# A change to a kernel

A Trainium2 kernel in raw Bass. Each change is traced through the code before it is run; then its result is given, and at the end why.

## The inputs

The reference program's inputs, by name, type and shape:

~~~text
x: float32 [50000, 160]
src: int32 [25000]
dst: int32 [25000]
edge_attr_10: float32 [25000, 10]
edge_attr_16: float32 [25000, 16]
edge_attr_4: float32 [25000, 4]
edge_attr_8: float32 [25000, 8]
node_vec1: float32 [50000, 1]
node_vec1_n2: float32 [50000, 1]
node_vec1_n3: float32 [50000, 1]
L0_gnn_W_sc_s: float32 [64, 64]
L0_gnn_W_sc_v: float32 [32, 32]
L0_gnn_W1_s: float32 [64, 64]
L0_gnn_W1_v: float32 [32, 32]
L0_gnn_W2_s: float32 [96, 64]
L0_gnn_W2_v: float32 [96, 32]
L0_gnn_W3: float32 [96, 1]
L0_gnn_fcW1: float32 [8, 64]
L0_gnn_fcW2: float32 [64, 192]
L1_gnn_W_si0: float32 [64, 64]
L1_gnn_W_si1: float32 [32, 32]
L1_gnn_W_l1_0: float32 [64, 64]
L1_gnn_W_l1_1: float32 [32, 32]
L1_gnn_W_l2_00: float32 [64, 64]
L1_gnn_W_l2_10: float32 [32, 64]
L1_gnn_W_l2_01: float32 [64, 32]
L1_gnn_W_l2_11: float32 [32, 32]
L1_gnn_W_fc1: float32 [10, 100]
L1_gnn_W_fc2: float32 [100, 192]
L2_gnn_Wfc1: float32 [16, 64]
L2_gnn_Wfc2: float32 [64, 192]
L2_gnn_Wsc0: float32 [64, 64]
L2_gnn_Wsc1: float32 [32, 32]
L2_gnn_Wl1_0: float32 [64, 64]
L2_gnn_Wl1_1: float32 [32, 32]
L2_gnn_Wl2_s: float32 [96, 64]
L2_gnn_Wl2_v: float32 [96, 32]
L2_gnn_Wa: float32 [96, 1]
L3_gnn_Ws_sc_a: float32 [64, 64]
L3_gnn_Wv_sc_a: float32 [32, 32]
L3_gnn_Ws_sc_c: float32 [64, 64]
L3_gnn_Wv_sc_c: float32 [32, 32]
L3_gnn_Ws_l1_a: float32 [64, 64]
L3_gnn_Wv_l1_a: float32 [32, 32]
L3_gnn_Ws_l1_c: float32 [64, 64]
L3_gnn_Wv_l1_c: float32 [32, 32]
L3_gnn_W_fc1: float32 [10, 100]
L3_gnn_W_fc2: float32 [100, 192]
L3_gnn_Ws_l2_a: float32 [96, 96]
L3_gnn_Wv_l2_a: float32 [96, 96]
L3_gnn_Ws_l2_c: float32 [96, 96]
L3_gnn_Wv_l2_c: float32 [96, 96]
L3_gnn_Ws_l3: float32 [96, 64]
L3_gnn_Wv_l3: float32 [96, 32]
~~~

## The kernel

This version passes the check below. Parts that the changes do not touch are left out, as marked.

~~~python
import numpy as np
import concourse.bass as bass
from concourse import mybir
from contextlib import ExitStack
N_NODES, N_EDGES = 50000, 25000
S, V = 64, 32
F = S + 3 * V
XW = F + 4
CH = 128
P = 128
BT = 4
NBLK = 100
NP = NBLK * BT * P
NPAIR = 98
NT = 2 * NPAIR
EP = NT * P
EA = 38
RING = 8
TRING = 4
LRING = 32
HELD = (1, 2)
SCATTER_LAG = 8
OWN_GATES = 32
SQRT_LAG = [2, 2, 2, 3]
APPLY_LAG = [4, 3, 3, 4]
STORE_LAG = [5, 4, 4, 5]
A_LEAD = [5, 2, 2, 2]
QUAD = 4
NRING = 8
X_EARLY = 4
OUT_LAG = 7
XGR = 4
AW = 2 + F
AW3 = 2 * F
MW = 32
SRC_AT, Y_AT, DST_AT = 14, 18, 26
MF = 96
MC = 4 * MF
# ... lines 39 to 41 left out
XC = 4 + 2 * F + 4 + 2 * 30
EA_AT = 2 * F + 8
W1C = 2 * F
SCC = BT * F + S
FAR = 262144.0
R3 = float(1.0 / np.sqrt(3.0))
C_S, C_X = float(np.sin(np.pi / 8.0)), float(np.cos(np.pi / 8.0))
EPS = 1e-5
SORT_COLS = 784
ZN, ZRUNS = 2592, 25
Z_FIRST, Z_OPEN, Z_PER_PAIR = 9, 4, 3
TWO_PI_HI = 6.28125
TWO_PI_LO = float(2 * np.pi - 6.28125)
GUESS = float(0x5f3759df)
ROUND = 12582912.0
r = lambda n: float(1.0 / np.sqrt(float(n)))
LAYERS = [
# ... lines 59 to 67 left out
NAMES = [
# ... lines 69 to 79 left out
PACKED = [L["hid"] == 64 for L in LAYERS]
FC1C = [P if PACKED[l] else 2 * P for l in range(4)]
FC2C = [384 if PACKED[l] else 192 for l in range(4)]
WAT, WCOLS = [], 0
# ... lines 84 to 90 left out
SC_ALL = sum(SCC * m["groups"] for m in LAYERS)
L2_AT, W2_AT, SMALL = 0, 480, 480 + 3 * W2C
V_BLOCKS = [(0, MF, 0, 32), (1, 0, 32, MF), (2, 64, 0, 64), (3, 0, 64, MF), (4, 32, 0, MF)]
def laid_out(w):
# ... lines 95 to 132 left out
    return main, small, self_rows
def back(k, turn, lag, ring=RING):
    return (k - lag) % ring, turn + (k - lag) // ring
def steps(eng, first, last, steady, body, ring=RING):
    lo, hi = steady
    for q in range(first, lo):
        body(q, q % ring, q // ring)
    if hi > lo:
        with eng.Fori(0, (hi - lo) // ring) as i:
            for k in range(ring):
                body(i * ring + (lo + k), k, i + lo // ring)
    for q in range(hi, last):
        body(q, q % ring, q // ring)
def within(q, lo, hi):
    return lo <= q < hi if isinstance(q, int) else True
def wait(eng, sem, value):
    if isinstance(value, int) and value <= 0:
        return
    eng.wait_ge(sem, value)
def alone(eng, passed):
    eng.sem_inc(passed, 1)
def build(nc, nodes, front, back_rows, gate_rows, pairs, first4, eattr, main, small, self_rows, mark_rows, out):
    f32, i32, bf16 = mybir.dt.float32, mybir.dt.int32, mybir.dt.bfloat16
    ALU, ACT, AX = mybir.AluOpType, mybir.ActivationFunctionType, mybir.AxisListType
    ctx = ExitStack()
    with ctx:
        def sb(name, shape, dt=f32):
            return ctx.enter_context(nc.sbuf_tensor(name, shape, dt))
        def sem(name):
            return ctx.enter_context(nc.semaphore(name))
        def sems(name, n):
            return [sem(f"{name}{i}") for i in range(n)]
        xtab = [nodes] + [nc.dram_tensor(f"x_after_{l}", (NP, F), f32, kind="Internal").ap() for l in range(3)]
        agg = nc.dram_tensor("aggregates", (NP, AW), f32, kind="Internal").ap()
        rec_pairs = nc.dram_tensor("sorted_pairs", (EP, 2), i32, kind="Internal").ap()
        rec_attr = nc.dram_tensor("sorted_attr", (EP, EA), f32, kind="Internal").ap()
        rec_first4 = nc.dram_tensor("sorted_first4", (EP, 4), f32, kind="Internal").ap()
        flag_row = nc.dram_tensor("run_flags", (1, EP), bf16, kind="Internal").ap()
        dst_row0 = nc.dram_tensor("given_dst", (1, EP), f32, kind="Internal").ap()
        wide = sb("wide", [P, EP])
        flags_all = wide[:, 0:EP // 2].bitcast(bf16)
        meta_all = sb("meta_all", [P, NPAIR, MW])
        dst_index = sb("dst_index", [P, NPAIR, 2], i32)
        needed = sb("needed", [1, NBLK], i32)
        held = wide[:, EP // 2:EP // 2 + LRING * 2 * AW].rearrange("p (r t c) -> p r t c", r=LRING, t=2)
        dst_marks = sb("dst_marks", [P, NPAIR, 2, 4])
        dst_count = sb("dst_count", [P, NPAIR, 2])
        ident = sb("ident", [P, P])
        ones = sb("ones", [P, 1])
        eps = sb("eps", [P, 1])
        half_pi = sb("half_pi", [P, 1])
        weights = sb("weights", [P, WCOLS])
        gate_all = sb("gate_all", [P, NBLK * BT * 3])
        sc_cols = sb("sc_cols", [P, 2 * SCC])
        sc = [sc_cols[:, 0:SCC * L["groups"]] for L in LAYERS]
        fc1, fc2, w1 = ([weights[:, WAT[l][key]:WAT[l][key] + n(l)] for l in range(4)] for key, n in (
            ('fc1', lambda l: FC1C[l]), ('fc2', lambda l: FC2C[l]), ('w1', lambda l: W1C * LAYERS[l]["groups"])))
        aw = [AW, AW, AW, AW3]
        w2 = [sb(f"w2_{l}", [P, W2C if l < 3 else W2C3]) for l in range(4)]
        meta = sb("meta", [P, RING, MW])
        xg = sb("xg", [P, XGR, XC])
        nT = sb("nT", [P, 2, 5 * P])
        xT = nT[:, :, 0:3 * P]
        msg = sb("msg", [P, 2, 2, 4, MF])
        dprod = sb("dprod", [P, 2, 3, 32])
        arena = sb("arena", [P, NRING * BT * (F + AW)])
        o1, o2, o3, o4 = 512, 512 + 4 * 384, 512 + 4 * 384 + 4 * F, 512 + 4 * 384 + 4 * F + 2 * 3 * 2 * P
        hT = arena[:, 0:o1].rearrange("p (b c) -> p b c", b=2)
        wy = arena[:, o1:o2].rearrange("p (b t h c) -> p b t h c", b=2, t=2, h=4)
        fsum = arena[:, o2:o3].rearrange("p (b t c) -> p b t c", b=2, t=2)
        aggT = arena[:, o3:o4].rearrange("p (b h e) -> p b h e", b=2, h=3)
        tot = arena[:, o4:o4 + TRING * 2 * (2 + AW3)].rearrange("p (r t c) -> p r t c", r=TRING, t=2)
        n1 = NRING * BT * AW
        n2 = n1 + NRING * BT * F
        an = arena[:, 0:n1].rearrange("p (r t c) -> p r t c", r=NRING, t=BT)
        xn = arena[:, n1:n2].rearrange("p (r c) -> p r c", r=NRING)
        place = lambda k: (k + NRING - X_EARLY) % NRING
        assert o4 + TRING * 2 * (2 + AW3) <= n1 + place(0) * BT * F
        second = wide[:, EP // 2:EP // 2 + XGR * BT * F].rearrange("p (r t c) -> p r t c", r=XGR, t=BT)
        attr = sb("attr", [P, NRING, BT, 3])
# ... lines 213 to 221 left out
        of_extra = sb("of_extra", [P, 2])
        def part(a, n, rows=NPAIR):
            return arena[0:rows, a:a + n]
        less0 = part(1536, 256)
# ... lines 226 to 256 left out
        two_banks = [ctx.enter_context(nc.psum_tensor(f"bank{i}", [P, 1024], f32)) for i in range(4)]
        bank = [two_banks[i // 2][:, (i % 2) * 512:(i % 2) * 512 + 512] for i in range(8)]
        passed_any = sem("passed")
        passed = {e: passed_any for e in ("sp", "gp", "pe", "dve", "act")}
# ... lines 261 to 279 left out
        FIRST_ATTRS = 14
# ... lines 281 to 285 left out
        extra_gated, tot_summed = sem("extra_gated"), sem("tot_summed")
        meta_in, ea_in = sems("meta_in", RING), sems("ea_in", XGR)
        gathered, spread = sems("gathered", RING), sems("spread", RING)
# ... lines 289 to 295 left out
        TRIG_OPS, ROOT_OPS = 7, 12
# ... lines 297 to 308 left out
        EDGE_STEADY = (RING, 96)
        FIRST_STEADY = (2 * RING, 96)
        NODE_STEADY = (NRING, 96)
        LOADS_STEADY = (NRING, 88)
        def edge_count(l, q):
            return q + (l * NPAIR + 1)
        def slot_count(l, k, turn):
            return turn + (l * slot_uses[k] + 1)
        def given_count(l, k, turn):
            return turn * (RING // XGR) + (k // XGR + l * len(range(k % XGR, NPAIR, XGR)) + 1)
        def node_count(l, b):
            return b + (l * NBLK + 1)
        node_uses = [len(range(k, NBLK, NRING)) for k in range(NRING)]
        def node_slot(l, k, turn):
            return turn + (l * node_uses[k] + 1)
        def bank_of(G, k, j):
            if G == 2:
                return bank[4 + j], 0
            return (bank[4 + 2 * (k % 2)], j * F) if j < 3 else (bank[5 + 2 * (k % 2)], 0)
# ... lines 328 to 331 left out
        def _(sp):
# ... lines 333 to 341 left out
            def bring_flags(c, landed):
                sp.dma_start(flags_all[:, c * piece:(c + 1) * piece], flag_row[:, c * piece:(c + 1) * piece].to_broadcast([P, piece]))\
                    .then_inc(landed, 16)
            bring_flags(0, flags_in_first)
            for l in range(4):
                L = LAYERS[l]
                def edge_loads(q, k, turn):
                    if within(q, 0, NPAIR):
# ... lines 350 to 355 left out
                        sp.dma_start(meta[:, k, :], meta_all[:, bass.ds(pair, 1), :]
                                     .rearrange("p o c -> p (o c)")).then_inc(meta_in[k], 16)
                        wait(sp, turned, edge_count(l, q - XGR))
                        if l == 0 and isinstance(q, int) and q == FIRST_ATTRS:
                            sp.wait_ge(attr_moved, 16)
                        alone(sp, passed["sp"])
                        sp.dma_start(xg[:, k % XGR, EA_AT:XC].rearrange("p (t c) -> p t c", t=2)[:, :, 0:L["rad"]],
                                     ea[:, bass.ds(pair, 1), :, L["at"]:L["at"] + L["rad"]]
                                     .rearrange("p o t c -> p (o t) c")).then_inc(ea_in[k % XGR], 16)
                        if l == 0 and isinstance(q, int) and RING - 1 <= q < RING + 5:
                            bring_flags(1 + (q - (RING - 1)), flags_in)
                if l == 0:
                    sp.wait_ge(meta_ready, 1)
# ... lines 369 to 372 left out
                if l == 2:
                    sp.wait_ge(dst_ready, 1)
                steps(sp, 0, NPAIR, EDGE_STEADY if l else FIRST_STEADY, edge_loads)
                if l == 0:
                    sp.dma_start(gate_all[:, :], gate_rows).then_inc(gates_in, 16)
# ... lines 378 to 380 left out
                def row_load(b, k):
                    at = b if isinstance(b, int) else sp.snap(b)
                    sp.dma_start(xn[:, place(k)], xrows[bass.ds(at, 1)].rearrange("o p c -> (o p) c")).then_inc(x_in[k], 16)
                for k in range(NRING if l else 0):
                    sp.wait_ge(stored[k], 16 * l * node_uses[k])
                if l == 0:
                    for n in range(Z_OPEN):
                        sp.wait_ge(zeroed[n], 16 * len(range(n, ZRUNS, Z_OPEN)))
                for k in range(X_EARLY):
                    row_load(k, k)
                if l in HELD:
                    for t in range(2):
                        sp.wait_ge(tot_out[t], edge_count(l, NPAIR - 1))
                else:
                    for k in range(RING):
                        sp.wait_ge(spread[k], 32 * slot_uses[k] * (l + 1))
                if l == HELD[0]:
                    sp.wait_ge(needed_ready, 1)
                def aggregate_load(b, k):
                    at = b if isinstance(b, int) else sp.snap(b)
                    if l in (0, 3):
                        wait(sp, x_added, b + ({0: 1, 3: NBLK + 1}[l] - NRING) if not isinstance(b, int) or b >= NRING else 0)
                    elif not isinstance(b, int) or b >= NRING:
                        wait(sp, sc_ready, 2 * (b + (l * NBLK + 1 - NRING)))
                    if l in HELD:
                        pairs_needed = sp.value_load(needed[0:1, bass.ds(at, 1)], min_val=1, max_val=NPAIR)
                        sp.wait_ge(landed, pairs_needed + (l - HELD[0]) * NPAIR)
                    alone(sp, passed["sp"])
                    sp.dma_start(an[:, k].rearrange("p t c -> p (t c)"),
                                 arows[bass.ds(at, 1)].rearrange("o p c -> (o p) c")).then_inc(a_in[k], 16)
                def node_loads(b, k, turn):
                    if isinstance(b, int) and b == 0:
                        for n in range(A_LEAD[l]):
                            aggregate_load(n, n)
                    if l == 3 and within(b, OUT_LAG, NBLK + OUT_LAG):
                        kk, tt = back(k, turn, OUT_LAG, NRING)
                        done = b - OUT_LAG
                        if not isinstance(b, int):
                            done = sp.snap(done)
                        sp.wait_ge(normed, node_count(l, b - OUT_LAG))
                        alone(sp, passed["sp"])
                        sp.dma_start(out_rows[bass.ds(done, 1)].rearrange("o p c -> (o p) c"), xn[:, place(kk)]).then_inc(stored[kk], 16)
                    if not within(b, 0, NBLK):
                        return
                    if not isinstance(b, int) or b >= X_EARLY:
                        wait(sp, stored[k], node_slot(l, k, turn - 1) * 16)
                        alone(sp, passed["sp"])
# ... lines 428 to 434 left out
        def _(gp):
# ... lines 436 to 442 left out
            for first, n, moved in ((0, FIRST_ATTRS * 2, attr_moved_first), (FIRST_ATTRS * 2, NT - FIRST_ATTRS * 2, attr_moved)):
                rows = slice(first * P, (first + n) * P)
                gp.dma_start(rec_attr[rows, :].rearrange("(q e) c -> q (e c)", q=P), eattr[rows, :].rearrange("(q e) c -> q (e c)", q=P)).then_inc(moved, 16)
            gp.wait_ge(flag_ready, 1)
            unsorted = gp.value_load(flag, min_val=0, max_val=1)
            with gp.If(unsorted > 0):
# ... lines 449 to 455 left out
                gp.dma_start(wide[:, :].rearrange("p (a n) -> p a n", n=EP // 4),
                             dst_row0.rearrange("o (a n) -> o a n", n=EP // 4).to_broadcast([P, 4, EP // 4])).then_inc(bcast_in, 16)
                gp.sem_inc(ranks_free, 1)
                with gp.Fori(0, NT) as t:
# ... lines 460 to 464 left out
                    at = bass.IndirectOffsetOnAxis(ap=sort_s[:, 8:9].bitcast(i32), axis=0)
                    gp.indirect_dma_start(rec_pairs, at, sort_pair, None).then_inc(scattered, 16)
                    gp.indirect_dma_start(rec_first4, at, sort_attr[:, 0:4], None).then_inc(scattered, 16)
                    gp.indirect_dma_start(rec_attr, at, sort_attr, None).then_inc(scattered, 16)
                    gp.wait_ge(scattered, t * 48 + 48)
                    gp.sem_inc(ranks_free, 1)
# ... lines 471 to 480 left out
            for l in range(4):
                for k in range(NRING):
                    wait(gp, stored[k], l * node_uses[k] * 16)
                def gather(q):
                    wait(gp, turned, edge_count(l, q - XGR))
                    if l == 0:
                        wait(gp, y_ready, edge_count(l, q - XGR))
                    for t in range(2):
                        at = bass.IndirectOffsetOnAxis(ap=meta_all[:, q, t:t + 1].bitcast(i32), axis=0)
                        if l == 0:
                            gp.indirect_dma_start(xg[:, q % XGR, t * XW:(t + 1) * XW], None, (front, back_rows)[t], at).then_inc(gathered[q % RING], 16)
                        else:
                            gp.indirect_dma_start(xg[:, q % XGR, 4 + t * F:4 + (t + 1) * F], None, xtab[l], at).then_inc(gathered[q % RING], 16)
                def scatter(p, t):
                    if l < 3:
                        gp.wait_ge(tot_out[t], edge_count(l, p))
                    else:
                        gp.wait_ge(tot_summed, p + 1)
                    rows = held[:, p % LRING, t, :] if l in HELD else tot[:, p % TRING, t, 0:AW]
                    at = bass.IndirectOffsetOnAxis(ap=meta_all[:, p, 2 + t:3 + t].bitcast(i32), axis=0)
                    gp.indirect_dma_start(agg, at, rows, None, bounds_check=NP - 1, oob_is_err=False).then_inc(spread[p % RING], 16)
                def has_landed(first, p):
                    for k in range(RING):
                        uses = len(range(k, p + 1, RING))
                        if uses:
                            gp.wait_ge(spread[k], slot_count(l, k, uses - 1) * 32)
                    gp.sem_inc(landed, p + 1 - first)
                if l in HELD:
                    sent = 0
                    for q in range(NPAIR):
                        gather(q)
                        while sent < (q - SCATTER_LAG + 1) * 4 // 3:
                            scatter(sent // 2, sent % 2)
                            sent += 1
                    counted = 0
                    for n in range(sent, 2 * NPAIR):
                        scatter(n // 2, n % 2)
                        if n % 2:
                            has_landed(counted, n // 2 - 3)
                            counted = n // 2 - 2
                    has_landed(counted, NPAIR - 1)
                else:
                    for q in range(NPAIR + 6):
                        if q < NPAIR:
                            gather(q)
                        if l == 0 and q == 6:
                            for n in range(Z_OPEN):
                                gp.wait_ge(zeroed[n], 16 * len(range(n, ZRUNS, Z_OPEN)))
# ... lines 529 to 533 left out
                def bring_gates(b, k):
                    at = b * (BT * 3)
                    if not isinstance(b, int):
                        at = gp.snap(at)
                    wait(gp, y_sum, node_count(l, b + 1 - NRING))
                    alone(gp, passed["gp"])
                    gp.tensor_copy(attr[:, k:k + 2].rearrange("p r t c -> p (r t c)"), gate_all[:, bass.ds(at, 2 * BT * 3)])\
                        .then_inc(attr_copied, 2)
# ... lines 542 to 576 left out
                def make_gates(b, k):
                    four = slice(k, k + QUAD)
                    wait(gp, y_sum, b + (QUAD - NRING))
                    gp.wait_ge(sin_ready, b + QUAD)
                    alone(gp, passed["gp"])
                    for n in range(2):
                        last = gp.tensor_tensor(gates[:, four, :, n], waves[:, four, n], attr[:, four, :, 0], ALU.mult)
                    last.then_inc(gates_ready, QUAD)
                def bring_marks(q):
                    for t in range(2):
                        at = bass.IndirectOffsetOnAxis(ap=dst_index[:, q, t:t + 1], axis=0)
                        gp.indirect_dma_start(dst_marks[:, q, t, :], None, mark_rows, at).then_inc(marks_in, 16)
                def gate_and_add(b, k, turn):
                    part = k % QUAD
                    ahead = QUAD - part
                    coming = (b + ahead, (k + ahead) % NRING, turn + (k + ahead) // NRING)
                    def angle_steps(*which):
                        if within(b, 0, NBLK - QUAD):
                            for n in which:
                                angle_step(n, *coming)
                    if part == 0:
                        if isinstance(b, int) and b == 0:
                            for n in range(7):
                                angle_step(n, b, k, turn)
                        make_gates(b, k)
                    angle_steps(*((), (0,), (3,), (6,))[part])
                    gp.wait_ge(gates_ready, b + 1)
                    gp.wait_ge(a_in[k], node_slot(l, k, turn) * 16)
                    alone(gp, passed["gp"])
                    row = an[:, k, :, 2:AW]
                    x = xn[:, place(k)].rearrange("p (t c) -> p t c", t=BT)
                    gp.tensor_tensor(row, row, gates[:, k, :, 0:1].to_broadcast([P, BT, F]), ALU.mult).then_inc(gated, 1)
                    angle_steps(*((), (1,), (4,), ())[part])
                    gp.wait_ge(gated, b + 1)
                    gp.wait_ge(nturned, node_count(l, b))
                    alone(gp, passed["gp"])
                    gp.tensor_tensor(x, x, row, ALU.add).then_inc(x_added, 1)
                    angle_steps(*((), (2,), (5,), ())[part])
                def add_both(b, k, turn):
                    kk, tt = back(k, turn, 1, NRING)
                    if within(b, 0, NBLK):
                        gp.wait_ge(a_in[k], node_slot(l, k, turn) * 16)
                        gp.wait_ge(nturned, node_count(l, b))
                        alone(gp, passed["gp"])
                        x = xn[:, place(k)].rearrange("p (t c) -> p t c", t=BT)
                        gp.tensor_tensor(x, x, an[:, k, :, 2:AW], ALU.add).then_inc(x_added, 1)
                    if within(b, 1, NBLK + 1):
                        gp.wait_ge(second_gated, b)
                        gp.wait_ge(x_added, b + NBLK)
                        alone(gp, passed["gp"])
                        x = xn[:, place(kk)].rearrange("p (t c) -> p t c", t=BT)
                        gp.tensor_tensor(x[:, 3], x[:, 3], second[:, kk % XGR, 1], ALU.add).then_inc(first_added, 1)
                        gp.wait_ge(first_added, b)
                        alone(gp, passed["gp"])
                        gp.tensor_tensor(x[:, 2:4], x[:, 2:4], second[:, kk % XGR, 2:4], ALU.add).then_inc(second_added, 1)
                def node_moves(b, k, turn):
                    if l == 3 and k % 2 == 0 and within(b, 0, NBLK):
                        bring_gates(b, k)
                    if l == 0:
                        gate_and_add(b, k, turn)
                    if l == 3:
                        add_both(b, k, turn)
                if l in HELD:
                    gp.sem_inc(attr_copied, OWN_GATES)
                    marked = 0
                    for b in range(OWN_GATES, NBLK, 2):
                        while l == 1 and marked < NPAIR and 66 + 2.6 * marked < 3.4 * (b - 3):
                            bring_marks(marked)
                            marked += 1
                        bring_gates(b, b % NRING)
                    if l == 1:
                        for q in range(marked, NPAIR):
                            bring_marks(q)
                else:
                    steps(gp, 0, NBLK + (l == 3), NODE_STEADY, node_moves, NRING)
        @block.tensor
        def _(pe):
# ... lines 654 to 667 left out
            pe.wait_ge(attr_in0, 16)
            rows = attr_rows.rearrange("q (t e c) -> q t e c", t=2, c=4)
            cols = [f[:, t * P:(t + 1) * P] for f in (src1, idx1, dst1) for t in range(2)]
            cols += [rows[:, t, :, c] for t in range(2) for c in range(4)]
            for n, c in enumerate(cols):
                o = (n % 4) * NPAIR
# ... lines 674 to 697 left out
            for l in range(4):
                L = LAYERS[l]
                G = L["groups"]
# ... lines 701 to 704 left out
                def edge_products(q, k, turn):
# ... lines 706 to 708 left out
                    if given:
                        pe.wait_ge(gathered[k], slot_count(l, k, turn) * 32)
                        pe.wait_ge(ea_in[k % XGR], given_count(l, k, turn) * 16)
                        wait(pe, turned_out, edge_count(l, q - 1))
                        for c in range(3):
# ... lines 714 to 785 left out
                def node_products(b, k, turn):
# ... lines 787 to 802 left out
                    if G == 1:
                        A, B = bank[4 + 2 * (kk % 2)], bank[5 if l == 0 else 5 + 2 * (kk % 2)]
                        fresh = l == 0
                        def last_tile():
                            if not fresh:
                                mm(B[:, 0:F], ident[:, :], an[:, kk, 3, 2:AW], start=True, stop=False)
                            mm(B[:, 0:F], turned_x[4], sc[l][:, 3 * F + S:4 * F + S], start=fresh, stop=False)
                            mm(B[:, 0:S], turned_x[3], sc[l][:, 3 * F:3 * F + S], start=False, stop=True).then_inc(sc_ready, 1)
# ... lines 811 to 816 left out
                        if not fresh:
                            pe.wait_ge(a_in[kk], node_slot(l, kk, tt) * 16)
                            alone(pe, passed["pe"])
                            mm(A[:, 0:3 * F].rearrange("p (t c) -> p t c", t=3), ident[:, :], an[:, kk, 0:3, 2:AW], start=True, stop=False)
# ... lines 821 to 826 left out
                    else:
                        two = lambda ap, n: ap.rearrange("p (g c) -> p g c", c=n)
                        W = two(sc[l], SCC)
                        def product(j, lo, hi, c, at, **flags):
                            return mm(two(bank[4 + j][:, 0:2 * F], F)[:, :, lo:hi], turned_x[c], W[:, :, at:at + hi - lo], **flags)
# ... lines 832 to 849 left out
        def _(act):
# ... lines 851 to 856 left out
            def clear(run):
                act.dma_start(zrows[run], blank).then_inc(zeroed[run % Z_OPEN], 16)
# ... lines 859 to 863 left out
            for l in range(4):
                L = LAYERS[l]
                G = L["groups"]
                tb = [bank[4], bank[7]] if G == 1 else [bank[7], bank[7]]
                def edge_copies(q, k, turn):
                    k2 = k % 2
                    if l == 0 and isinstance(q, int) and q < RING:
                        at = Z_FIRST + Z_PER_PAIR * q
                        for run in range(at, min(at + Z_PER_PAIR, ZRUNS)):
                            clear(run)
                    if within(q, 0, NPAIR):
                        act.wait_ge(turned, edge_count(l, q))
                        wait(act, f_ready, edge_count(l, q - 2))
                        nc.scalar.activation(xT[:, k2, :], bank[0][:, 0:3 * P], ACT.Copy).then_inc(turned_out, 1)
                    def totals(t):
                        kk, tt = back(k, turn, 4)
                        act.wait_ge(tot_ready[t], edge_count(l, q - 4))
                        slot = (q - 4) % LRING if l in HELD else kk % TRING
                        to = held if l in HELD else tot
                        if l in HELD:
                            if t == 0 and q - 4 >= LRING:
                                wait(act, spread[kk], slot_count(l, kk, tt - LRING // RING) * 32)
                        elif t == 0 and (l or within(q, 8, NPAIR + 8)):
                            wait(act, spread[k], slot_count(l, k, turn - 1) * 32)
                        if l < 2:
                            last = nc.scalar.activation(to[:, slot, t, 0:AW], tb[t][:, 0:AW], ACT.Copy)
                        elif l == 2:
                            nc.scalar.activation(of_extra[:, t:t + 1], tb[t][:, 0:1], ACT.Copy,
                                                 scale=meta[:, kk, DST_AT + 3 * t:DST_AT + 1 + 3 * t]).then_inc(extra_gated, 1)
                            act.wait_ge(extra_gated, 2 * q - (7 - t))
                            alone(act, passed["act"])
                            last = nc.scalar.activation(to[:, slot, t, 2:AW], tb[t][:, 2:AW], ACT.Copy,
                                                        scale=of_extra[:, t:t + 1])
                        else:
                            for g in range(2):
                                last = nc.scalar.activation(to[:, slot, t, 2 + g * F:2 + (g + 1) * F], tb[t][:, g * F:(g + 1) * F],
                                                            ACT.Copy, scale=meta[:, kk, DST_AT + 1 + 3 * t + g:DST_AT + 2 + 3 * t + g])
                        last.then_inc(tot_out[t], 1)
                    if within(q, 4, NPAIR + 4):
                        totals(0)
                    if within(q, 1, NPAIR + 1):
# ... lines 905 to 908 left out
                        else:
                            act.wait_ge(meta_in[k1], slot_count(l, k1, t1) * 16)
                        wait(act, msg_ready, edge_count(l, q - 3))
                        alone(act, passed["act"])
# ... lines 913 to 918 left out
                        last.then_inc(wy_ready, 1)
                    if G == 2 and within(q, 1, NPAIR + 1):
                        k1, t1 = back(k, turn, 1)
                        act.wait_ge(f_ready, edge_count(l, q - 1))
                        wait(act, msg_ready, edge_count(l, q - 3))
                        for t in range(2):
                            last = nc.scalar.activation(fsum[:, k1 % 2, t, :], bank[3 + t][:, 0:F], ACT.Copy,
                                                        scale=meta[:, k1, 14 + 2 * t:15 + 2 * t])
                        last.then_inc(fa_out, 1)
                    if within(q, 4, NPAIR + 4):
                        totals(1)
                    if within(q, 0, NPAIR):
                        act.wait_ge(h_ready, edge_count(l, q))
                        wait(act, w_ready, edge_count(l, q - 2))
                        width = FC1C[l]
                        nc.scalar.activation(hT[:, k2, 0:width], bank[1][:, 0:width],
                                             ACT.Silu if L["silu"] else ACT.Relu, scale=L["hs"]).then_inc(h_act, 1)
                steps(act, 0, NPAIR + 4, (NPAIR + 4, NPAIR + 4) if l in HELD else EDGE_STEADY, edge_copies)
                def sines(b, k):
                    four = slice(k, k + QUAD)
                    act.wait_ge(trig_ready, b + QUAD)
                    wait(act, gates_ready, b + (QUAD - NRING))
                    nc.scalar.activation(trig[:, four, 0], trig[:, four, 5], ACT.Abs).then_inc(abs_ready, QUAD)
                    nc.scalar.activation(waves[:, four, 0, :], trig[:, four, 5], ACT.Sin)
                    act.wait_ge(abs_ready, b + QUAD)
                    nc.scalar.activation(waves[:, four, 1, :], trig[:, four, 0], ACT.Sin, scale=-1.0,
                                         bias=half_pi[:, :]).then_inc(sin_ready, QUAD)
                orows = xtab[min(l + 1, 3)].rearrange("(b p t) c -> b p (t c)", p=P, t=BT)
                def node_copies(b, k, turn):
                    if l < 3 and within(b, STORE_LAG[l], NBLK + STORE_LAG[l]):
                        kk, tt = back(k, turn, STORE_LAG[l], NRING)
                        done = b - STORE_LAG[l]
                        if not isinstance(b, int):
                            done = act.snap(done)
                        act.wait_ge(normed, node_count(l, b - STORE_LAG[l]))
                        alone(act, passed["act"])
                        act.dma_start(orows[bass.ds(done, 1)].rearrange("o p c -> (o p) c"), xn[:, place(kk)]).then_inc(stored[kk], 16)
                    if within(b, 0, NBLK):
                        act.wait_ge(nturned, node_count(l, b))
                        wait(act, sc_ready, 2 * (b + (l * NBLK - 1)))
                        nc.scalar.activation(nT[:, k % 2, :], two_banks[k % 2][:, 0:5 * P], ACT.Copy).then_inc(nturned_out, 1)
                        if l == 0 and isinstance(b, int) and b == 0:
                            sines(b, k)
                        if l == 0 and k % QUAD == QUAD - 1 and within(b, 0, NBLK - QUAD):
                            sines(b + 1, (k + 1) % NRING)
                    if l == 3 and within(b, 1, NBLK + 1):
                        kk, tt = back(k, turn, 1, NRING)
                        wait(act, second_added, b + (1 - 1 - XGR))
                        act.wait_ge(attr_copied, node_count(l, b - 1))
                        act.wait_ge(sc_ready, 2 * (b + l * NBLK))
# ... lines 969 to 989 left out
        def _(dve):
            count = [0]
            def link(ins):
                count[0] += 1
                ins.then_inc(chain, 1)
                dve.wait_ge(chain, count[0])
            two = lambda ap: ap.rearrange("q (e c) -> q e c", c=2)
            def turn_fields(done):
                nc.vector.tensor_copy(dst1, two(pairs1)[:, :, 1])
                nc.vector.tensor_copy(src1, two(pairs1)[:, :, 0])
                nc.vector.tensor_copy(nxt1, next1[:, 1:2])
                nc.vector.tensor_copy(prv1[:, 0:1], prev1[:, 1:2])
                done(nc.vector.tensor_copy(prv1[:, 1:256], two(pairs1)[:, 0:255, 1]))
            def compare_fields(done):
                done(nc.vector.tensor_tensor(same1, dst1, prv1, ALU.is_equal))
                nc.vector.tensor_copy(flag1, same1)
                nc.vector.tensor_copy(later1[:, 0:255], same1[:, 1:256])
                done(nc.vector.tensor_tensor(later1[:, 255:256], dst1[:, 255:256], nxt1, ALU.is_equal))
                done(nc.vector.scalar_tensor_tensor(out=idx1, in0=later1, scalar=FAR, in1=dst1, op0=ALU.mult, op1=ALU.add))
# ... lines 1009 to 1021 left out
            dve.wait_ge(viol_summed, 1)
            nc.vector.tensor_scalar(flag, bank[0][0:1, 0:1], 0.5, None, ALU.is_gt).then_inc(flag_ready, 1)
            dve.wait_ge(cols_turned, 1)
            dve.wait_ge(flag_ready, 1)
            unsorted = dve.value_load(flag, min_val=0, max_val=1)
            with dve.If(unsorted > 0):
# ... lines 1028 to 1037 left out
                CH = EP // SORT_COLS
# ... lines 1039 to 1041 left out
                    def then(ins, at):
                        ins.then_inc(sort_chain, 1)
                        dve.wait_ge(sort_chain, at)
                        alone(dve, passed["dve"])
# ... lines 1046 to 1067 left out
                def again(ins):
                    chained[0] += 1
                    ins.then_inc(sort_chain, 1)
                    dve.wait_ge(sort_chain, chained[0])
# ... lines 1072 to 1104 left out
            def scale_edge_weights(l):
                L = LAYERS[l]
                for t in range(FC2C[l] // 192):
                    in_place(fc2[l][:, 192 * t:192 * t + 160], L["w"])
                    in_place(fc2[l][:, 192 * t + 160:192 * t + 192], L["w"] * R3)
                for g in range(L["groups"]):
                    for t in range(2):
                        o = g * W1C + t * F
                        in_place(w1[l][:, o:o + S], L["fs"])
                        last = in_place(w1[l][:, o + S:o + F], L["fv"])
                return last
# ... lines 1116 to 1121 left out
            nc.vector.tensor_copy(count_last, bank[0][0:1, 0:NPAIR])
            nc.vector.tensor_scalar(needed[:, :], bank[0][0:1, 3 * P:3 * P + NBLK], 1.0, None, ALU.max).then_inc(needed_ready, 1)
            link(nc.vector.tensor_copy(count_whole, bank[0][0:1, P:P + NPAIR]))
            link(nc.vector.tensor_tensor_scan(count_past[:, 1:NPAIR], count_whole[:, 0:NPAIR - 1], count_last[:, 0:NPAIR - 1],
# ... lines 1126 to 1139 left out
            for l in range(4):
                L = LAYERS[l]
                G = L["groups"]
                def scale_self():
                    dve.wait_ge(sc_in, 16 * (l + 1))
                    for g in range(G):
                        for t in range(BT):
                            o = g * SCC + t * F
                            s_end = o + (2 * S if t == 3 else S)
                            in_place(sc[l][:, o:s_end], L["sc"])
                            last = in_place(sc[l][:, s_end:s_end + 3 * V], L["scv"])
                    last.then_inc(sc_scaled, 1)
                def edge_vectors(q, k, turn):
                    k2 = k % 2
                    if isinstance(q, int) and q == 4:
                        scale_self()
                    if l == 0 and isinstance(q, int) and 8 <= q < 11:
                        last = scale_edge_weights(q - 7)
                        if q == 10:
                            last.then_inc(later_scaled, 1)
                    if l == 3 and within(q, 4, NPAIR + 4):
                        kk, tt = back(k, turn, 4)
                        dve.wait_ge(tot_out[1], edge_count(l, q - 4))
                        alone(dve, passed["dve"])
                        nc.vector.tensor_tensor(tot[:, kk % TRING, :, 2:AW], tot[:, kk % TRING, :, 2:AW],
                                                tot[:, kk % TRING, :, AW:AW + F], ALU.add).then_inc(tot_summed, 1)
                    def running_sums():
                        slot = k2
                        dve.wait_ge(msg_turned, edge_count(l, q - 2))
                        if l == 0:
                            dve.wait_ge(flags_in_first, 16)
                            if not isinstance(q, int) or q >= 16:
                                dve.wait_ge(flags_in, 96)
                        for t in range(2):
                            wait(dve, tot_ready[t], edge_count(l, q - 4))
                        wait(dve, scanned, edge_count(l, q - 3))
                        alone(dve, passed["dve"])
                        row = (q - 2) * (2 * P)
                        if not isinstance(q, int):
                            row = dve.snap(row)
                        for c in range(3):
                            turned_msg = bank[5 + c // 2][:, (c % 2) * 2 * P:(c % 2 + 1) * 2 * P]
                            before = 0.0 if isinstance(q, int) and q == 2 else aggT[:, 1 - slot, c, 2 * P - 1:2 * P]
                            last = nc.vector.tensor_tensor_scan(aggT[:, slot, c, :], flags_all[:, bass.ds(row, 2 * P)], turned_msg,
                                                                before, ALU.mult, ALU.add)
                        last.then_inc(scanned, 1)
                    def gate_directions(ahead):
                        ka, ta = back(k, turn, -ahead)
                        pair = q + ahead if isinstance(q, int) else dve.snap(q + ahead)
                        dve.wait_ge(meta_in[ka], slot_count(l, ka, ta) * 16)
                        dve.wait_ge(gathered[ka], slot_count(l, ka, ta) * 32)
                        alone(dve, passed["dve"])
                        nc.vector.tensor_copy(meta[:, ka, SRC_AT:SRC_AT + 2], xg[:, ka % XGR, 0:2])
                        nc.vector.tensor_copy(meta[:, ka, SRC_AT + 2:SRC_AT + 4], xg[:, ka % XGR, 2 * XW - 4:2 * XW - 2]).then_inc(src_attr, 1)
                        dve.wait_ge(src_attr, edge_count(l, q + ahead))
                        of_src = meta[:, ka, SRC_AT:SRC_AT + 4].rearrange("p (t c) -> p t c", t=2)[:, :, 0:1]
# ... lines 1196 to 1204 left out
                    if not within(q, 0, NPAIR):
                        return
                    if l == 0 and isinstance(q, int) and q == 0:
                        gate_directions(0)
                    if l == 0 and within(q, 0, NPAIR - 1):
                        gate_directions(1)
                    if G == 2:
                        dve.wait_ge(meta_in[k], slot_count(l, k, turn) * 16)
                    wait(dve, msg_ready, edge_count(l, q - 1))
                    if G == 1:
# ... lines 1215 to 1225 left out
                    dve.wait_ge(wy_ready, edge_count(l, q))
                    fv = f[:, :, S:F].rearrange("p t (d v) -> p t d v", d=3)
                    nc.vector.tensor_tensor(dprod[:, :, :, :], wy[:, k2, :, 1:4, S:96], fv, ALU.mult).then_inc(dprod_ready, 1)
                    nc.vector.tensor_tensor(msg[:, k2, :, :, 0:S], wy[:, k2, :, :, 0:S],
                                            f[:, :, None, 0:S].to_broadcast([P, 2, 4, S]), ALU.mult)
                    last = nc.vector.tensor_tensor(msg[:, k2, :, 1:4, S:MF],
                                                   wy[:, k2, :, 0:1, S:MF].to_broadcast([P, 2, 3, V]), fv, ALU.mult)
                    if G == 1:
                        last.then_inc(f_free, 1)
                    dve.wait_ge(dprod_ready, edge_count(l, q))
                    nc.vector.tensor_reduce(msg[:, k2, :, 0, S:MF], dprod[:, :, :, :].rearrange("p t d v -> p t v d"),
                                            AX.X, ALU.add).then_inc(msg_ready, 1)
                steps(dve, 0, NPAIR + (4 if l == 3 else 2), EDGE_STEADY if l else FIRST_STEADY, edge_vectors)
                def node_vectors(b, k, turn):
                    k2 = k % 2
                    base = b * 2 + 2 * l * NBLK
                    kk, tt = back(k, turn, 1, NRING)
                    ka = (k - 2) % NRING if k % 2 == 0 else 0
                    stt = nc.vector.scalar_tensor_tensor
                    v, a, c, found = (bank[7][:, 8 * n:8 * n + 8].rearrange("p (r t) -> p r t", r=2) for n in range(4))
                    y = newton[:, :, :]
                    R = rstd[:, ka:ka + 2, :]
                    ops = [lambda: nc.vector.tensor_scalar(v, mv[:, ka:ka + 2, :, 1], EPS, None, ALU.add),
                           lambda: nc.vector.tensor_scalar(y.bitcast(i32), v.bitcast(i32), -0.5, GUESS, ALU.mult, ALU.add)]
                    for n in range(3):
                        ops += [lambda: stt(out=a, in0=y, scalar=-0.5, in1=v, op0=ALU.mult, op1=ALU.mult),
                                lambda: nc.vector.tensor_tensor(c, a, y, ALU.mult),
                                lambda to=y if n < 2 else found: stt(out=to, in0=c, scalar=1.5, in1=y, op0=ALU.add, op1=ALU.mult)]
                    ops.append(lambda: nc.vector.tensor_copy(R, found))
                    ops.append(lambda: stt(out=shift[:, ka:ka + 2, :], in0=mv[:, ka:ka + 2, :, 0], scalar=-1.0, in1=found,
                                           op0=ALU.mult, op1=ALU.mult))
                    done = [0]
                    rooted = l == 0 and k % 2 == 0 and within(b, 2, NBLK + 1)
                    def root(n=1):
                        for _ in range(n):
# ... lines 1261 to 1274 left out
                    def inverse():
                        if l and within(b, late, NBLK + late):
                            dve.wait_ge(std_ready, b + ((l - 1) * NBLK + 1 - late))
                            nc.vector.reciprocal(rstd[:, ki, :], std[:, ki, :]).then_inc(rstd_ready, 1)
                    def negated_mean():
                        if l and within(b, late, NBLK + late):
                            dve.wait_ge(rstd_ready, b + ((l - 1) * NBLK + 1 - late))
                            stt(out=shift[:, ki, :], in0=mv[:, ki, :, 0], scalar=-1.0, in1=rstd[:, ki, :],
                                op0=ALU.mult, op1=ALU.mult).then_inc(shift_ready, 1)
# ... lines 1284 to 1320 left out
                    def statistics(ks):
                        for j in range(BT):
                            last = nc.vector.bn_stats(stats[:, ks % 2, j, :], xn[:, place(ks), j * F:(j + 1) * F])
                            if j == BT - 1:
                                last.then_inc(stats_ready, 1)
                            root()
                            if j == 0:
                                inverse()
                            if j == 2:
                                negated_mean()
                    def moments(ks):
                        for j in range(BT):
                            last = nc.vector.bn_aggr(mv[:, ks, j, :], stats[:, ks % 2, j, :])
                            if j == BT - 1:
                                last.then_inc(mv_ready, 1)
                            root(2 if j == BT - 1 else 1)
# ... lines 1337 to 1351 left out
                    if not within(b, 0, NBLK):
                        root(ROOT_OPS + 1)
                        inverse()
                        negated_mean()
                        return
                    products()
                    dve.wait_ge(y_stt, base + 2)
                    dve.sem_inc(y_sum, 1)
                    statistics(k)
                    dve.wait_ge(stats_ready, node_count(l, b))
                    alone(dve, passed["dve"])
                    moments(k)
                steps(dve, 0, NBLK + (2 if l == 3 else 1), (OWN_GATES, 96) if l in HELD else NODE_STEADY, node_vectors, NRING)
                if l == 1:
                    dve.wait_ge(marks_in, 16 * NT)
                    done = [0]
                    def then(ins):
                        done[0] += 1
                        ins.then_inc(count_chain, 1)
                        dve.wait_ge(count_chain, done[0])
                    per_tile = meta_all[:, :, DST_AT:DST_AT + 6].rearrange("p q (t c) -> p q t c", t=2)
                    a_dst, c_dst, s_dst = (dst_marks[:, :, :, c] for c in range(3))
                    then(nc.vector.tensor_scalar(dst_count[:, :, :], dst_count[:, :, :], 1.0, None, ALU.max))
                    then(nc.vector.reciprocal(dst_count[:, :, :], dst_count[:, :, :]))
                    then(nc.vector.tensor_tensor(dst_count[:, :, :], dst_count[:, :, :], dst_count[:, :, :], ALU.mult))
# ... lines 1377 to 1380 left out
def kernel(**inputs):
    import concourse.bacc as bacc
    from concourse.bass_utils import run_bass_kernel_spmd
    a = {n: np.asarray(v) for n, v in inputs.items()}
    rows = lambda n, fill=0: np.full((n, 1), fill)
    feature = list(range(S)) + [S + 3 * v + d for d in range(3) for v in range(V)]
    below = lambda v: np.concatenate([v, np.zeros((NP - N_NODES, v.shape[1]), np.float32)], axis=0)
    x = a["x"][:, feature]
    marks = np.concatenate([a["node_vec1"], a["node_vec1_n2"], a["node_vec1_n3"]], axis=1)
    wide = np.concatenate([marks, np.zeros((N_NODES, 1), np.float32)], axis=1)
    nodes, front, back_rows = below(x), below(np.concatenate([wide, x], axis=1)), below(np.concatenate([x, wide], axis=1))
    gate_rows = below(marks).reshape(NBLK, P, BT * 3).transpose(1, 0, 2).reshape(P, NBLK * BT * 3)
    main, small, self_rows = laid_out(a)
    pad = EP - N_EDGES
    pairs = np.stack([np.concatenate([a["src"], np.zeros(pad, np.int32)]),
                      np.concatenate([a["dst"], np.full(pad, N_NODES, np.int32)])], axis=1)
# ... lines 1397 to 1403 left out
    given = {n: nc.dram_tensor(n, v.shape, mybir.dt.from_np(v.dtype), kind="ExternalInput").ap()
             for n, v in arrays.items()}
    out = nc.dram_tensor("out", (NP, F), mybir.dt.float32, kind="ExternalOutput").ap()
# ... lines 1407 to 1412 left out
~~~

## The check

Each version is built for the chip and then run in the instruction-level simulator with its race detector on. The run must end, and the outputs must be finite and agree with the reference within bounds. A version can fail by a data race, a semaphore race, a deadlock, NaN or inf, wrong values, a read of memory that it has not written, or a refusal by the build. The simulator fills memory that was never written with NaN and refuses most reads of bytes that still belong to an earlier tile. The race detector takes semaphore waits and drains, with what follows from them, as order. Queue order serves between TensorE's matmuls and transposes, except in the row-tile case below; on another engine it does not order a compute instruction's write after an earlier compute instruction's read, whatever the distance. It also counts as data races, when nothing orders them, two engines on one PSUM bank and 32-partition quadrant, reads included; two matmuls from different row tiles of one tiling mode into one bank and quadrant; and two Pool instructions in which different Q7 cores both read or both write the same 16 partitions, the cores being counted from each operand's start partition. A wait on an engine's compute instruction covers its earlier compute instructions. Most reads of SBUF or PSUM bytes last written under another tensor's name are refused, padding included.

## Change 1, to the kernel above

~~~diff
--- before.py
+++ after.py
@@ -17,9 +17,10 @@
 EA = 38
 RING = 8
 TRING = 4
-LRING = 32
-HELD = (1, 2)
+HELD = (1, 2, 3)
+LRING = [0, 38, 38, 24]
 SCATTER_LAG = 8
+SCATTER_RATE = [0, 1.2, 1.2, 1.85]
 OWN_GATES = 32
 SQRT_LAG = [2, 2, 2, 3]
 APPLY_LAG = [4, 3, 3, 4]
@@ -174,7 +175,8 @@
         meta_all = sb("meta_all", [P, NPAIR, MW])
         dst_index = sb("dst_index", [P, NPAIR, 2], i32)
         needed = sb("needed", [1, NBLK], i32)
-        held = wide[:, EP // 2:EP // 2 + LRING * 2 * AW].rearrange("p (r t c) -> p r t c", r=LRING, t=2)
+        held_at = [None, EP // 2, EP // 2, EP // 2 + XGR * BT * F]
+        held = [l and wide[:, held_at[l]:held_at[l] + LRING[l] * 2 * AW].rearrange("p (r t c) -> p r t c", r=LRING[l], t=2) for l in range(4)]
         dst_marks = sb("dst_marks", [P, NPAIR, 2, 4])
         dst_count = sb("dst_count", [P, NPAIR, 2])
         ident = sb("ident", [P, P])
@@ -391,6 +393,8 @@
                 if l in HELD:
                     for t in range(2):
                         sp.wait_ge(tot_out[t], edge_count(l, NPAIR - 1))
+                    if l == 3:
+                        sp.wait_ge(tot_summed, NPAIR)
                 else:
                     for k in range(RING):
                         sp.wait_ge(spread[k], 32 * slot_uses[k] * (l + 1))
@@ -496,7 +500,7 @@
                         gp.wait_ge(tot_out[t], edge_count(l, p))
                     else:
                         gp.wait_ge(tot_summed, p + 1)
-                    rows = held[:, p % LRING, t, :] if l in HELD else tot[:, p % TRING, t, 0:AW]
+                    rows = held[l][:, p % LRING[l], t, :] if l in HELD else tot[:, p % TRING, t, 0:AW]
                     at = bass.IndirectOffsetOnAxis(ap=meta_all[:, p, 2 + t:3 + t].bitcast(i32), axis=0)
                     gp.indirect_dma_start(agg, at, rows, None, bounds_check=NP - 1, oob_is_err=False).then_inc(spread[p % RING], 16)
                 def has_landed(first, p):
@@ -509,7 +513,7 @@
                     sent = 0
                     for q in range(NPAIR):
                         gather(q)
-                        while sent < (q - SCATTER_LAG + 1) * 4 // 3:
+                        while sent < int((q - SCATTER_LAG + 1) * SCATTER_RATE[l]):
                             scatter(sent // 2, sent % 2)
                             sent += 1
                     counted = 0
@@ -636,7 +640,7 @@
                         gate_and_add(b, k, turn)
                     if l == 3:
                         add_both(b, k, turn)
-                if l in HELD:
+                if l in (1, 2):
                     gp.sem_inc(attr_copied, OWN_GATES)
                     marked = 0
                     for b in range(OWN_GATES, NBLK, 2):
@@ -878,11 +882,15 @@
                     def totals(t):
                         kk, tt = back(k, turn, 4)
                         act.wait_ge(tot_ready[t], edge_count(l, q - 4))
-                        slot = (q - 4) % LRING if l in HELD else kk % TRING
-                        to = held if l in HELD else tot
-                        if l in HELD:
-                            if t == 0 and q - 4 >= LRING:
-                                wait(act, spread[kk], slot_count(l, kk, tt - LRING // RING) * 32)
+                        slot = (q - 4) % LRING[l] if l in (1, 2) else kk % TRING
+                        to = held[l] if l in (1, 2) else tot
+                        if l in (1, 2):
+                            if t == 0 and q - 4 >= LRING[l]:
+                                before = q - 4 - LRING[l]
+                                wait(act, spread[before % RING], slot_count(l, before % RING, before // RING) * 32)
+                        elif l == 3:
+                            if t == 0:
+                                wait(act, tot_summed, q - 7)
                         elif t == 0 and (l or within(q, 8, NPAIR + 8)):
                             wait(act, spread[k], slot_count(l, k, turn - 1) * 32)
                         if l < 2:
@@ -933,7 +941,7 @@
                         width = FC1C[l]
                         nc.scalar.activation(hT[:, k2, 0:width], bank[1][:, 0:width],
                                              ACT.Silu if L["silu"] else ACT.Relu, scale=L["hs"]).then_inc(h_act, 1)
-                steps(act, 0, NPAIR + 4, (NPAIR + 4, NPAIR + 4) if l in HELD else EDGE_STEADY, edge_copies)
+                steps(act, 0, NPAIR + 4, (NPAIR + 4, NPAIR + 4) if l in (1, 2) else EDGE_STEADY, edge_copies)
                 def sines(b, k):
                     four = slice(k, k + QUAD)
                     act.wait_ge(trig_ready, b + QUAD)
@@ -1161,7 +1169,12 @@
                         kk, tt = back(k, turn, 4)
                         dve.wait_ge(tot_out[1], edge_count(l, q - 4))
                         alone(dve, passed["dve"])
-                        nc.vector.tensor_tensor(tot[:, kk % TRING, :, 2:AW], tot[:, kk % TRING, :, 2:AW],
+                        slot = (q - 4) % LRING[l]
+                        if q - 4 >= LRING[l]:
+                            before = q - 4 - LRING[l]
+                            dve.wait_ge(spread[before % RING], slot_count(l, before % RING, before // RING) * 32)
+                            alone(dve, passed["dve"])
+                        nc.vector.tensor_tensor(held[l][:, slot, :, 2:AW], tot[:, kk % TRING, :, 2:AW],
                                                 tot[:, kk % TRING, :, AW:AW + F], ALU.add).then_inc(tot_summed, 1)
                     def running_sums():
                         slot = k2
@@ -1235,7 +1248,7 @@
                     dve.wait_ge(dprod_ready, edge_count(l, q))
                     nc.vector.tensor_reduce(msg[:, k2, :, 0, S:MF], dprod[:, :, :, :].rearrange("p t d v -> p t v d"),
                                             AX.X, ALU.add).then_inc(msg_ready, 1)
-                steps(dve, 0, NPAIR + (4 if l == 3 else 2), EDGE_STEADY if l else FIRST_STEADY, edge_vectors)
+                steps(dve, 0, NPAIR + (4 if l == 3 else 2), (FIRST_STEADY, EDGE_STEADY, EDGE_STEADY, (NPAIR + 4, NPAIR + 4))[l], edge_vectors)
                 def node_vectors(b, k, turn):
                     k2 = k % 2
                     base = b * 2 + 2 * l * NBLK
@@ -1361,7 +1374,7 @@
                     dve.wait_ge(stats_ready, node_count(l, b))
                     alone(dve, passed["dve"])
                     moments(k)
-                steps(dve, 0, NBLK + (2 if l == 3 else 1), (OWN_GATES, 96) if l in HELD else NODE_STEADY, node_vectors, NRING)
+                steps(dve, 0, NBLK + (2 if l == 3 else 1), (OWN_GATES, 96) if l in (1, 2) else NODE_STEADY, node_vectors, NRING)
                 if l == 1:
                     dve.wait_ge(marks_in, 16 * NT)
                     done = [0]
~~~

### Trace

1. Hunks in order.
   - Constants: `HELD` gains 3, `LRING` becomes `[0, 38, 38, 24]`, `SCATTER_RATE` is new.
   - `held` becomes a list of views of `wide`, layer 3 starting past `second`.
   - SP: in layer 3 the `spread` waits give way to `tot_out`, `tot_summed` and per-block `landed`.
   - Pool: scatter source `held[l]`, rate per layer, gates-ahead branch kept to (1, 2).
   - ACT `totals`: slots and waits for layers 1 and 2; `tot_summed` in layer 3; unrolling kept to (1, 2).
   - DVE: the layer 3 sum goes from `tot` into `held[3]` after a `spread` wait; its edge loop is unrolled; node loop condition (1, 2).

2. Space in `wide`. EP = 196*128 = 25088, EP//2 = 12544, F = 160, AW = 162. Layers 1 and 2 cover 12544 + 38*324 = 24856, inside 25088. `second` is 12544..15104. Layer 3 covers 15104 + 24*324 = 22880. No tensor grows, and `held[3]` is disjoint from `second`. Flags end at 12544. Other views in lines 213 to 256 are not shown.

3. Are columns 0:2 of a layer 3 row ever written? DVE writes `2:AW`, while the scatter reads all 162. Layer 1 writes `to[:, slot, t, 0:AW]` over all 38 slots, so every float of 12544..24856 was written as `wide`, finite. The stale pair lands in `agg` columns 0:2; the printed layer 3 consumer `add_both` reads `an[:, k, :, 2:AW]`. The value is harmless.

4. Can layer 3 sums overwrite rows that layer 2 scatters still read? DVE at q = 4 waits `tot_out[1]` for pair 0, which follows PE's work, which follows `gathered`. Pool issues that gather only after `has_landed(counted, NPAIR - 1)` of layer 2 waited on every `spread`. The chain orders DVE after those reads, and after the ACT writes that fed them.

5. Ring reuse in layer 3. DVE step q handles pair q-4 in slot (q-4)%24. The first reuse is q = 28: slot 0, `before` = 0, wait `spread[0]` at `slot_count(3,0,0)*32` = (3*13+1)*32 = 1280. At q = 101: pair 97, slot 1, `before` = 73, semaphore 1, turn 9. The value names that scatter pair and both its tiles. Pool reads only after `tot_summed >= p+1`, so the read follows the write.

6. Several scatters share a `spread` semaphore, and the Trainium skill's DMA page warns that increments of DMAs in flight on one semaphore can fill an earlier count. Pairs 0, 8 and 16 all raise the semaphore awaited at q = 28. Is this a new semaphore race? The kernel before the change already waits so: with a ring of 32, pair 32 waits for pair 0 on a semaphore that pairs 8 and 16 share, and `has_landed` does likewise. All increments come from the one Pool queue, and that version passes the same detector. The change introduces no different kind of incrementer.

7. `tot` in layer 3. ACT at q writes slot (q-4)%4, last used by pair q-8, whose sum makes `tot_summed` q-7: exactly the new wait. For q = 4..7 the value is non-positive and skipped. Does the removed `spread` wait leave those four writes open? They follow `tot_ready`, hence layer 3 gathers, hence Pool's waits on every `stored[k]` of layer 2. Those stores end the node phase that used the same `arena` bytes. In the steady loop q starts at 8, giving 1. Covered.

8. `arena` at the node phase. `an` ends at 5184; `tot` is 4224..6800. Loads into `an` follow `tot_out` of pair 97 on both tiles and `tot_summed` 98, the last read of `tot`. hT, wy, fsum and aggT reads precede the last `tot_ready`. Early `x` loads go to places 4..7, from 7744 up; places 0..3 come later in the SP queue. Safe.

9. Does `landed` count right? Layer 3 waits `pairs_needed + 2*98`. Layer 3 sends int(90*1.85) = 166 scatters beside the gathers; at n = 167 `has_landed(0, 80)` adds 81, the next adds 1, and the closing call completes 98. Layers 1 and 2 send 108; n = 109 gives `has_landed(0, 51)`, adding 52, and the rest sums to 98. `needed` depends on destinations, not the layer, and `needed_ready` was waited in layer 1. Each `agg` row keeps its layer-independent scatter index. The exact loading indices in lines 428 to 434 are not shown.

10. Deadlock in layers 1 and 2? ACT at q waits for pair q-42. At q = 42 that is pair 0, sent by gather 9. At q = 95 it is pair 53, sent when (g-7)*1.2 reaches 108, so g = 97, whose gather needs `turned` of 93 only. At q = 96 it is pair 54, in the tail after gather 97. ACT at q has already passed `turned` q, enough for gathers through q+4. At q = 101 pair 59 is in the tail too. No cycle.

11. Deadlock in layer 3? DVE q = 28 needs pair 0, complete at gather 9 (int(3.7) = 3 scatters). At q = 101 pair 73 needs about gather 87 or 88, turned pair 84. ACT's wait for `tot_summed` needs DVE's step q-4, behind it. In the other direction, gather 8 is followed by scatter (0,0), waiting for DVE step 4, for which gathers through 8 suffice; gather 97 ends with pair 82, DVE step 86. No cycle.

12. The DVE unrolling runs q = 0..101 with integers; branches for integer row and `pair` already serve head and tail trips. `before` and `slot` in `edge_vectors` do not collide with the locals of `running_sums`. The sum has two SBUF inputs starting at partition 0 and an SBUF output of shape [128, 2, 160], legal. `held[0]` is 0 and layer 0 never indexes it.

13. Pool's node branch: layer 3 still reaches `steps(... node_moves)` because the gates-ahead condition is (1, 2), so `attr_copied` and `add_both` counts are unchanged. Its adds merely follow the tail scatters. SP waits on `landed`, produced before that phase, so no loop forms. Further uses of `HELD` in left-out lines cannot be judged.

14. Forecast: no printed line yields a fault. The riskiest new access is the DVE write into `held[3]`, over bytes of layer 2's ring and its own earlier scatters; the `spread[before % RING]` wait and the gather chain close it. The remaining doubt lies in shared `spread` counts and left-out lines. A pass is expected.

Verdict before the run: it passes the check (chance of passing: 82 in 100).

### Result

The version passed the check. It also gave the right result on a Trainium2 chip.

## Why change 1 passed

A near version failed with a data race:

~~~text
RaceCondition: Single-core race (core 0)
WRITE(arena) without proper synchronization with prior op READ(arena) which is DVE instruction #8217, but this WRITE is only synchronized with DVE instructions through #8215. The current op is SDMA packets on HWDGE queue of SP (qSPDynamicHW) engines 0,1,2,3,4,5,6,7,8,9,10,11,12,13,14,15 (#1411 on engine 0).
Prior Instruction I-31523 : DVE TensorTensor out=[dt.float32@wide_set+15430:[[25088, 128], [162, 2], [1, 160]]] in=[dt.float32@arena_set+4870:[[10304, 128], [322, 2], [1, 160]], dt.float32@arena_set+5030:[[10304, 128], [322, 2], [1, 160]]] op=AluOpType.add  update:S[tot_summed]++1
[cut]
~~~

From that version to this one:

~~~diff
--- before.py
+++ after.py
@@ -394,4 +394,6 @@
                     for t in range(2):
                         sp.wait_ge(tot_out[t], edge_count(l, NPAIR - 1))
+                    if l == 3:
+                        sp.wait_ge(tot_summed, NPAIR)
                 else:
                     for k in range(RING):
~~~

In layer 3 the weakest place is the hand-over of `arena` from `tot` to `an`. `tot` starts at column 4224 with 644 columns a slot; `an` ends at 5184, with 648 a slot. The sum for pair 97 reads `tot` slot 1, from 4870 to 5512: it starts inside `an` slot 7 (4536 to 5184) and runs on into `xn` place 0 (from 5184).

Before the change SP waited for every layer 3 `spread`, and `scatter` waits for `tot_summed`, so the sums were done. With 3 in `HELD` that wait goes. `tot_out` shows that ACT wrote `tot`, not that DVE has summed the last pair; `landed` covers `pairs_needed` pairs, which need not include the last. `sp.wait_ge(tot_summed, NPAIR)` restores the order: 98 sums finished before any aggregate load.

The near version lacks just that line. Its message names the sum with `update:S[tot_summed]++1`, reading `arena` at 4870 and 5030 and writing `wide` at 15430, which is `held[3]` slot 1. Pairs 1, 25, 49, 73 and 97 all fit that slot (97 % 4 = 1, 97 % 24 = 1); ACT's wait on `tot_summed` before it writes pair 97 covers the sums through pair 93, which leaves pair 97. The writer is an SP DMA ordered only through #8215, not #8217; its target is cut, and both the load of `an` slot 7 and a later `x` load into `xn` place 0 would touch these bytes, so which of them it is cannot be told. The deciding rule comes from the code and the message: a wait on ACT's write does not order a DMA behind DVE's later read.

The trace in hindsight. The forecast was right. Step 8 decided it: it put `an` (to 5184) over `tot` (4224 to 6800) and named `tot_summed` 98 as covering the last read, the very line the near version lacks. The recounts agree: 1280 in step 5, 166 and 108 scatters in step 9, gathers 9 and 97 in step 10.

Steps 2, 9 and 13 name left-out lines; step 8's claim about hT, wy, fsum and aggT also rests on lines not printed. Step 6 leaned on the earlier kernel's pass for shared `spread` counts; the checker accepts them here and the chip gave the right result, though that does not prove every timing safe.

To carry over. When a change moves the source of a scatter out of a buffer whose bytes are reused next, check that the wait before the reuse covers the new last reader (here DVE's sum), and not merely the writer or a partial count of scatters.
